# A change to a kernel

A Trainium2 kernel in raw Bass. Each change is traced through the code before it is run; then its result is given, and at the end why.

## The inputs

From the reference program:

~~~python
kernel_name = 'mk_gnn_preln_d4_gnn_r32_ba7d56'
~~~

The reference program's inputs, by name, type and shape:

~~~text
x: float32 [3125, 64]
src: int32 [53125]
dst: int32 [53125]
edge_attr_3: float32 [53125, 3]
edge_attr_64: float32 [53125, 64]
edge_weight: float32 [53125]
L0_gnn_W_self: float32 [64, 64]
L0_gnn_b_self: float32 [64]
L0_gnn_W_neigh: float32 [64, 64]
L0_gnn_b_neigh: float32 [64]
L1_gnn_Wd1: float32 [3, 64]
L1_gnn_bd1: float32 [64]
L1_gnn_g1: float32 [64]
L1_gnn_b1: float32 [64]
L1_gnn_Wd2: float32 [64, 64]
L1_gnn_bd2: float32 [64]
L1_gnn_g2: float32 [64]
L1_gnn_b2: float32 [64]
L1_gnn_W1: float32 [64, 64]
L1_gnn_W2: float32 [64, 64]
L1_gnn_W3: float32 [64, 64]
L2_gnn_u: float32 [16, 64]
L2_gnn_W1: float32 [128, 64]
L2_gnn_b1: float32 [64]
L2_gnn_g1: float32 [64]
L2_gnn_be1: float32 [64]
L2_gnn_W2: float32 [128, 64]
L2_gnn_b2: float32 [64]
L2_gnn_g2: float32 [64]
L2_gnn_be2: float32 [64]
~~~

## The kernel

This version passes the check below. Parts that the changes do not touch are left out, as marked.

~~~python
import numpy as np
import concourse.bass as bass
from concourse import mybir
from contextlib import ExitStack
F32 = mybir.dt.float32
BF16 = mybir.dt.bfloat16
I32 = mybir.dt.int32
U32 = mybir.dt.uint32
ALU = mybir.AluOpType
ACT = mybir.ActivationFunctionType
AX = mybir.AxisListType.X
N, D, E = 3125, 64, 53125
CH = 512
J = CH // 128
HALF = -(-E // (2 * CH)) * CH
NCH = HALF // CH
NIT = NCH // 2
B0 = E - HALF
OVER = HALF - B0
LASTA = CH - OVER
NB = -(-N // 128)
NBP = NB + 1
NPAIR = NBP // 2
NLAST = N - (NB - 1) * 128
NW = NBP * D
NV = NB * D
HR, HC = 125, E // 125
# ... lines 28 to 31 left out
def build(nc, T, out):
    ctx = ExitStack()
    with ctx:
# ... lines 35 to 37 left out
        def S(name, slot=None):
            key = name if slot is None else f"{name} [{slot}]"
            if key not in sems:
                sems[key] = ctx.enter_context(nc.semaphore(key.replace(" ", "_").strip("]").replace("[", "")))
            return sems[key]
        ring_unit = {
            "L0 msg made": 1, "L0 weight loaded": 16, "L1 w2 transposed": 1, "L1 split": 1, "d loaded": 16,
            "damp made": 1, "diff made": 1,  "ea loaded": 32,
            "ea product made": 1, "ea transposed": 1, "eaT copied": 1, "eu made": 1,
            "evacuated": 1, "expd made": 1, "hidden made": 1, "hidden summed": 1,
            "idx loaded": 16, "in transposed": 1,  "logits made": 1, "m carried": 1,
# ... lines 49 to 53 left out
        def past(n, each=1):
            return (n + 1) * each
        def n_chunks(before, n, each=1):
# ... lines 57 to 62 left out
            return n_chunks(layer, n, 16)
        def n_scanned(layer, n):
            return n_chunks(layer, n)
        def n_out_transposed(layer, n):
            return n_chunks(layer, n)
        def n_evacuated(layer, n):
            return n_chunks(layer, n)
# ... lines 70 to 83 stand in the diff
                "node bn ready", "x3 made", "h3 made", "x4 made"),
        }
        def stage(name):
            engine = next(e for e in stages if name in stages[e])
            return S(f"{engine} stages"), stages[engine].index(name) + 1
        def stage_of(name):
            counted.append(name)
            return stage(name)[0]
# ... lines 92 to 94 left out
        tab = [dram("table0", (NBP * 128, D)), dram("table1", (NBP * 128, 2 * D)),
               dram("table2", (NBP * 128, D)), dram("table3", (NBP * 128, D))]
        segs = [dram("scan0", (2 * HALF, D)), dram("scan1", (2 * HALF, 3 * D)),
                dram("scan2", (2 * HALF, D)), dram("scan3", (2 * HALF, D))]
        d_dram = dram("d_mlp", (128, HALF))
        keep = sb("keep", [128, HALF], BF16)
        arena = sb("arena", [128, HALF])
        x = sb("x", [128, NBP, D])
        hT = sb("hT", [128, NPAIR * 128])
        W = sb("W", [128, 12, 128])
        WSELF, WNEIGH, WD2, W1, W2, W3, W1A, W1B, W2A, W2B, WSELF_T, WNEIGH_T = range(12)
# ... lines 106 to 108 left out
        Wd1 = sb("Wd1", [X3 + 1, J * 2, D])
        bias0 = sb("bias0", [128, 2, D])
        ident = sb("ident", [128, 128])
        ones = sb("ones", [128, 128])
        upper = sb("upper", [128, 128])
        both = sb("both", [128, 128])
        small = sb("small", [128, 8, 32])
        rowidx = sb("rowidx", [128, NB], U32)
# ... lines 117 to 122 left out
        bnw = sb("bnw", [128, 2])
        bn = sb("bn", [128, 8])
        BROWS = 2 * 32 + 1
        brow = sb("brow", [BROWS, J * 2, D])
# ... lines 127 to 133 left out
        scanb = [sb(f"scan_ring{k}", [128, CH]) for k in range(2)]
        ostage = [sb(f"ostage{k}", [128, 2, J, D]) for k in range(2)]
        P = ctx.enter_context(nc.psum_tensor("psum", [128, 8, 512], F32))
        PF = P[:, :, :].rearrange("p b n -> p (b n)")
        def take(start):
            at = [start]
            def f(n):
                at[0] += n
                assert at[0] <= HALF
# ... lines 143 to 175 left out
        agg = a(NB * 3 * D)
        tabs = a(NBP * 2 * D).rearrange("p (b d) -> p b d", d=2 * D)
        w1n = a(NV).rearrange("p (b d) -> p b d", d=D)
        ea64 = [sb(f"ea64_{k}", [128, J, 2, D]) for k in range(2)]
        eaT = Gring[0][:, CH:2 * CH]
        def halves_of(arr, w=1):
            return bass.AP(tensor=arr.tensor, offset=0, ap=[[B0 * w, 2], [1, HALF * w]])
# ... lines 183 to 190 left out
        def events(i, first=False):
            return 0 if first else i * 4 - 2
        halves = (slice(0, 64), slice(64, 128))
        block = ctx.enter_context(nc.Block())
        @block.sync
        def _(sp):
            def load_idx(i, k):
                sp.dma_start(idx[k][:, :].rearrange("p (h j) -> p h j", h=2), chunk(T["src"], i, k)) \
                    .then_inc(S("idx loaded", k), 16)
            def first_idx():
                for k in range(2):
                    load_idx(0, k)
            def next_idx(layer, i, k):
                sp.wait_ge(S("gathered", k), n_gathered(layer, i + 1))
                load_idx(i + 1, k)
            for name, unit in ring_unit.items():
                for k in range(2):
                    sp.sem_inc(S(name, k), unit)
# ... lines 209 to 226 stand in the diff
            sp.dma_start(Wd1[X3:X3 + 1, :, :], T["L1_gnn_bd1"].partition_broadcast(J * 2).unsqueeze(0)) \
                .then_inc(S("weights loaded"), 16)
# ... lines 229 to 237 stand in the diff
                for k in range(2):
                    sp.dma_start(ea3[:, k * X3:(k + 1) * X3].rearrange("p (h x) -> p h x", h=2),
                                 chunk(T["edge_attr_3"], m, k, 3)).then_inc(S("x3 loaded"), 16)
            def load_weight(i, k):
                sp.dma_start(wgt[k].rearrange("p (h j) -> p h j", h=2), chunk(T["edge_weight"], i, k)) \
                    .then_inc(S("L0 weight loaded", k), 16)
            def load_dst(i):
                for hf in range(2):
                    vec = T["dst"][bass.ds(i * (2 * CH) + hf * B0, 2 * CH)]
                    sp.dma_start(dstb[halves[hf], 1:], vec.partition_broadcast(64)).then_inc(S("dst loaded"), 16)
            load_x3(0)
# ... lines 249 to 254 stand in the diff
            load_dst(1)
            def store_scan(layer, i, k):
                sp.wait_ge(S("evacuated", k), n_evacuated(layer, i + 1))
                sp.dma_start(scan_rows(layer, i, k), ostage[k][:, :, :, :].rearrange("p h j d -> p h (j d)")) \
                    .then_inc(S("scan stored", k), 16)
            def l0_body(i, first=False, later=2):
                for k in range(2):
                    if later:
                        next_idx(0, i, k)
                        sp.wait_ge(S("L0 msg made", k), past(i + 1))
# ... lines 265 to 267 left out
                if later == 2:
# ... lines 269 to 276 left out
            l0_body(NIT - 2, later=1)
            l0_body(NIT - 1, later=0)
            store_scan(0, NIT - 1, 1)
            def end_layer(layer):
                for k in range(2):
                    sp.wait_ge(S("gathered", k), n_gathered(layer, NIT))
                first_idx()
            end_layer(0)
            def tail_row(layer, w):
                for k in range(2):
                    sp.wait_ge(S("scan stored", k), n_scan_stored(layer, NIT))
                sp.dma_start(tail[:, 0:w], segs[layer][B0 - 1, :].partition_broadcast(128)) \
                    .then_inc(S("tail loaded", layer), 16)
# ... lines 290 to 293 left out
            node_table(1, "w3 copied", tabs)
            def load_d(i, k):
                sp.dma_start(dch[k], d_dram[:, at(i, k)]).then_inc(S("d loaded", k), 16)
# ... lines 297 to 319 left out
            sp.wait_ge(*stage("L0 merged"))
            tail_row(1, 3 * D)
            node_table(2, "w1a copied", tabs[:, :, 0:D])
            def load_ea(i, k):
                sp.wait_ge(S("ea transposed", k), past(i))
                for hf in range(2):
                    sp.dma_start(ea64[k][:, :, hf, :],
                                 T["edge_attr_64"][bass.ds(i * (2 * CH) + k * CH + hf * B0, CH), :]
                                 .rearrange("(p j) d -> p j d", j=J)).then_inc(S("ea loaded", k), 16)
# ... lines 329 to 338 left out
            sp.wait_ge(*stage("L1 merged"))
# ... lines 340 to 347 left out
            sp.wait_ge(*stage("L2 merged"))
# ... lines 349 to 352 left out
            sp.dma_start(out[(NB - 1) * 128:N, :], x[0:NLAST, NB - 1, :]).then_inc(S("out stored"), 16)
            sp.wait_ge(S("out stored"), 32)
        @block.gpsimd
        def _(pool):
            pool.memset(ident[:, :], 0.0).then_inc(S("consts begun"), 1)
            pool.memset(upper[:, :], 1.0).then_inc(S("consts begun"), 1)
            pool.iota(iota_i, [[1, 128]], base=0, channel_multiplier=0).then_inc(S("iota made"), 1)
            pool.wait_ge(S("consts begun"), 2)
            pool.affine_select(out=ident[:, :], in_=ident[:, :], compare_op=ALU.not_equal, fill=1.0, base=0,
                               pattern=[[-1, 128]], channel_multiplier=1).then_inc(S("ident made"), 1)
            pool.affine_select(out=upper[:, :], in_=upper[:, :], compare_op=ALU.is_ge, fill=0.0, base=0,
                               pattern=[[1, 128]], channel_multiplier=-1).then_inc(S("ident made"), 1)
            def gathers(layer, width, freed, freed_n=None):
                with pool.Fori(0, NIT) as i:
                    for k in range(2):
                        pool.wait_ge(S("table stored", layer), 16)
                        pool.wait_ge(S("idx loaded", k), n_idx_loaded(layer, i + 1))
                        pool.wait_ge(S(freed, k), (freed_n or past)(i))
                        pool.sem_inc(S("chunk cleared"), 1)
                        for j in range(J):
                            for hf in range(2):
                                q = hf * J + j
                                pool.indirect_dma_start(
                                    out=Gw(k, width)[:, j, hf, :], out_offset=None, in_=tab[layer],
                                    in_offset=bass.IndirectOffsetOnAxis(ap=idx[k][:, q:q + 1].bitcast(U32), axis=0)) \
                                    .then_inc(S("gathered", k), 16)
            def last_rows(layer, width):
                for k in range(2):
                    pool.wait_ge(S("scan stored", k), n_scan_stored(layer, NIT))
                for b in range(NB):
                    pool.indirect_dma_start(
                        out=agg[:, b * width:(b + 1) * width], out_offset=None, in_=segs[layer],
                        in_offset=bass.IndirectOffsetOnAxis(ap=rowidx[:, b:b + 1], axis=0)) \
                        .then_inc(S("last rows", layer), 16)
            gathers(0, D, "L0 msg made")
            pool.wait_ge(*stage("rowidx made"))
# ... lines 389 to 396 left out
        def _(pe):
            def to_channels(src, made, done, b=0):
                pe.wait_ge(*stage(made))
                for q in range(NPAIR):
                    last = nc.tensor.transpose(PF[:, b * 512 + q * 128:b * 512 + (q + 1) * 128],
                                               src[:, 2 * q:2 * q + 2, :].rearrange("p b d -> p (b d)"), ident[:, :])
                last.then_inc(stage_of(done), 1)
            def linear(rhs, b, done):
                for q in range(NPAIR):
                    last = nc.tensor.matmul(PF[:, b * 512 + q * 128:b * 512 + (q + 1) * 128],
                                            hT[:, q * 128:(q + 1) * 128], rhs, start=True, stop=True)
                last.then_inc(stage_of(done), 1)
            pe.wait_ge(S("ident made"), 2)
            pe.wait_ge(*stage("weights ready"))
            for n in range(2):
                last = nc.tensor.transpose(P[:, 0, n * 128:(n + 1) * 128], W[:, WSELF + n, :], ident[:, :])
# ... lines 413 to 421 stand in the diff
                                        one_b[0:HR, t * NB:(t + 1) * NB], start=(t == 0), stop=True,
                                        skip_group_check=True)
            last.then_inc(stage_of("first hist added"), 1)
            def x3_transposes(m, event=None):
                pe.wait_ge(S("x3 loaded"), (m + 1) * 32)
                if event is not None:
                    pe.wait_ge(S("gelu made"), past(event))
                for k in range(2):
                    last = nc.tensor.transpose(P[0:X3, 4, k * 128:(k + 1) * 128], ea3[:, k * X3:(k + 1) * X3],
                                               ident[:, :])
                last.then_inc(S("x3 transposed"), 1)
            def mlp1_products(m, first=False):
                pe.wait_ge(S("x3 copied"), m + 1)
                if not first:
                    pe.wait_ge(S("norms1 made"), m)
                for k in range(2):
                    last = nc.tensor.matmul(P[:, k, :], x3t[0:X3 + 1, k * 128:(k + 1) * 128],
                                            Wd1[:, :, :].rearrange("p r d -> p (r d)"), start=True, stop=True)
                last.then_inc(S("mlp1 made"), 1)
            def mlp2_products():
                for k in range(2):
                    nc.tensor.matmul(P[:, 2 + k, :], bones[0:BROWS, :], brow3[0:BROWS, :], start=True, stop=True)
                    for j in range(J):
                        last = nc.tensor.matmul(P[:, 2 + k, j * 128:(j + 1) * 128], y1[k][:, j::J], W[:, WD2, :],
                                                start=False, stop=True, skip_group_check=True)
                last.then_inc(S("mlp2 made"), 1)
            def norm_transpose(layer, k):
                for j in range(J):
                    last = nc.tensor.transpose(P[:, 4, j::J],
                                               mlp[layer][:, k * CH + j * 128:k * CH + (j + 1) * 128], ident[:, :])
                last.then_inc(S("norm transposed"), 1)
            def l0_in(i, k):
                pe.wait_ge(S("L0 msg made", k), past(i + 1))
                pe.wait_ge(S("scanned", 1 - k), n_scanned(0, i + k))
                for j in range(J):
                    last = nc.tensor.transpose(P[:, 5, j::J], msg[k][:, j * 128:(j + 1) * 128], ident[:, :])
                last.then_inc(S("in transposed", k), 1)
            def l0_out(i, k):
                pe.wait_ge(S("scanned", k), n_scanned(0, i + 1))
                pe.wait_ge(S("evacuated", 1 - k), n_evacuated(0, i + k))
                for j in range(J):
                    last = nc.tensor.transpose(P[:, 6, j * 128:(j + 1) * 128], scanb[k][:, j::J], ident[:, :])
                last.then_inc(S("out transposed", k), 1)
            def l0_hist(i):
                pe.wait_ge(S("onehots made"), i + 1)
                for t in range(HSTEP):
                    last = nc.tensor.matmul(P[:, 7, 0:NB], one_p[0:HR, t * 128:(t + 1) * 128],
                                            one_b[0:HR, t * NB:(t + 1) * NB], start=False, stop=True,
                                            skip_group_check=True)
                last.then_inc(S("hist added"), 1)
            def l0_body(i, first=False, more=True):
                g = events(i, first)
                if more:
                    x3_transposes(i + 1, g)
                    pe.wait_ge(S("x3 copied"), i + 2)
                else:
                    pe.wait_ge(S("gelu made"), past(g))
# ... lines 479 to 483 left out
                pe.wait_ge(S("gelu made"), past(g + 1))
# ... lines 485 to 487 left out
                pe.wait_ge(S("gelu made"), past(g + 2))
# ... lines 489 to 492 left out
                if not first:
                    pe.wait_ge(S("gelu made"), past(g + 3))
# ... lines 495 to 507 left out
            l0_out(NIT - 1, 1)
            pe.wait_ge(*stage("counts copied"))
            pe.wait_ge(S("evacuated", 1), n_evacuated(0, NIT))
            nc.tensor.matmul(P[:, 6, 0:NB], upper[:, :], small[:, 0, 0:NB], start=True, stop=True)
            nc.tensor.matmul(P[:, 6, 32:32 + NB], ones[:, :], small[:, 0, 0:NB], start=True, stop=True) \
                .then_inc(stage_of("prefix made"), 1)
            pe.wait_ge(S("norms2 made"), past(NIT))
# ... lines 515 to 524 stand in the diff
            linear(W[:, W3, :], 0, "w3 made")
            pe.wait_ge(*stage("w2 copied"))
            linear(W[:, W1, :], 4, "w1 made")
            pe.wait_ge(*stage("w3 copied"))
            pe.wait_ge(*stage("w1 copied"))
            def l1_out_m(i, k):
                pe.wait_ge(S("m scanned", k), past(i + 1))
                pe.wait_ge(S("m evacuated", 1 - k), past(i + k))
                for j in range(J):
                    last = nc.tensor.transpose(P[:, 2, j * 128:(j + 1) * 128], mrun[k][:, 1 + j:CH + 1:J], ident[:, :])
                last.then_inc(S("m transposed", k), 1)
            def l1_out(i, k):
                pe.wait_ge(S("scanned", k), n_scanned(1, i + 1))
                pe.wait_ge(S("evacuated", 1 - k), n_evacuated(1, i + k))
                for n, run in enumerate((srun[k], orun[k])):
                    for j in range(J):
                        last = nc.tensor.transpose(P[:, 3 + n, j * 128:(j + 1) * 128], run[:, j::J], ident[:, :])
                last.then_inc(S("out transposed", k), 1)
            def l1_body(i, first=False):
                for k in range(2):
                    pe.wait_ge(S("L1 split", k), past(i + 1))
                    pe.wait_ge(S("logits made", 1 - k), past(i + k))
                    for j in range(J):
                        last = nc.tensor.transpose(P[:, 0, j::J], part[k][:, j * 128:(j + 1) * 128], ident[:, :])
                    last.then_inc(S("L1 w2 transposed", k), 1)
                    pe.wait_ge(S("u made", 1 - k), past(i + k))
                    for j in range(J):
                        last = nc.tensor.transpose(P[:, 1, j::J], part[k][:, CH + j * 128:CH + (j + 1) * 128],
                                                   ident[:, :])
# ... lines 554 to 565 left out
            pe.wait_ge(*stage("h2T copied"))
            linear(W[:, W1A, :], 4, "w1a made")
            pe.wait_ge(*stage("w1a copied"))
            with pe.Fori(0, NIT) as i:
                for k in range(2):
                    pe.wait_ge(S("ea loaded", k), past(i + 1, 32))
                    pe.wait_ge(S("eaT copied", k), past(i))
                    for j in range(J):
                        last = nc.tensor.transpose(P[:, k, j::J], ea64[k][:, j, :, :].rearrange("p h d -> p (h d)"), ident[:, :])
                    last.then_inc(S("ea transposed", k), 1)
                    pe.wait_ge(S("eaT copied", k), past(i + 1))
                    pe.wait_ge(S("hidden made", k), past(i))
                    nc.tensor.matmul(P[:, 2 + k, :], W[:, W1B, :], eaT, start=True, stop=True) \
                        .then_inc(S("ea product made", k), 1)
                    pe.wait_ge(S("gathered", k), n_gathered(2, i + 1))
                    for j in range(J):
                        last = nc.tensor.matmul(P[:, 2 + k, j::J], pair(k, j), ident[:, :],
                                                start=False, stop=True, skip_group_check=True)
                    last.then_inc(S("hidden summed", k), 1)
            def combine(tag):
                for n, name in enumerate(("mean", "var")):
                    pe.wait_ge(*stage(f"{tag} {name} part made"))
                    nc.tensor.matmul(P[:, 7, n:n + 1], both[:, :], bn[:, 2 + n:3 + n], start=True, stop=True) \
                        .then_inc(stage_of(f"{tag} {name} summed"), 1)
            combine("edge bn")
            with pe.Fori(0, NIT) as i:
                for k in range(2):
                    pe.wait_ge(S("scanned", k), n_scanned(2, i + 1))
                    pe.wait_ge(S("evacuated", k), n_evacuated(2, i))
                    for j in range(J):
                        last = nc.tensor.transpose(P[:, k, j * 128:(j + 1) * 128], scanb[k][:, j::J], ident[:, :])
# ... lines 597 to 599 left out
            to_channels(tmp, "L2 merged", "agg2 transposed")
            pe.wait_ge(*stage("agg2T copied"))
            pe.wait_ge(*stage("edge bn ready"))
            for q in range(4):
                w = min(512, NPAIR * 128 - q * 512)
                nc.tensor.matmul(P[:, 4 + q, 0:w], W[:, W2A, :], hT[:, q * 512:q * 512 + w], start=True, stop=False)
                last = nc.tensor.matmul(P[:, 4 + q, 0:w], W[:, W2B, :], agg[:, q * 512:q * 512 + w],
                                        start=False, stop=True)
            last.then_inc(stage_of("z made"), 1)
            pe.wait_ge(*stage("z copied"))
            combine("node bn")
            pe.wait_ge(*stage("z activated"))
            for q in range(NPAIR):
                last = nc.tensor.transpose(PF[:, q * 128:(q + 1) * 128], agg[:, q * 128:(q + 1) * 128], ident[:, :])
            last.then_inc(stage_of("z transposed"), 1)
            pe.wait_ge(*stage("x3 made"))
            with pe.Fori(0, NIT) as i:
                for k in range(2):
                    pe.wait_ge(S("gathered", k), n_gathered(3, i + 1))
                    pe.wait_ge(S("scanned", k), n_scanned(3, i))
                    for j in range(J):
                        last = nc.tensor.transpose(P[:, 4 + k, j::J], pair(k, j), ident[:, :])
                    last.then_inc(S("in transposed", k), 1)
                    pe.wait_ge(S("scanned", k), n_scanned(3, i + 1))
                    pe.wait_ge(S("evacuated", k), n_evacuated(3, i))
                    for j in range(J):
                        last = nc.tensor.transpose(P[:, 6 + k, j * 128:(j + 1) * 128], scanb[k][:, j::J], ident[:, :])
# ... lines 627 to 633 stand in the diff
                    act.dma_start(cols[halves[hf], n:n + 1], T[name].rearrange("(p a) -> p a", a=1)) \
                        .then_inc(S("columns loaded"), 16)
            def copy(dst, src, need, done, scale=1.0):
                act.wait_ge(*stage(need))
                nc.scalar.activation(dst, src, ACT.Copy, scale=scale).then_inc(stage_of(done), 1)
            def evacuate(layer, i, k, bank):
                act.wait_ge(S("out transposed", k), n_out_transposed(layer, i + 1))
# ... lines 641 to 644 left out
            copy(W[:, WSELF_T:WNEIGH_T + 1, :].rearrange("p a d -> p (a d)"), P[:, 0, 0:256],
                 "L0 weights transposed", "L0 weights copied")
            copy(hT[:, :], PF[:, 0:NPAIR * 128], "h0 transposed", "h0T copied")
            def x3_copy(m):
                act.wait_ge(S("x3 transposed"), m + 1)
                nc.scalar.activation(x3t[0:X3, :], P[0:X3, 4, 0:256], ACT.Copy).then_inc(S("x3 copied"), 1)
            def squares(layer, n):
                act.wait_ge(S(f"mlp{layer + 1} made"), n + 1)
                nc.scalar.activation(square[layer], PF[:, layer * 2 * CH:(layer + 1) * 2 * CH], ACT.Square) \
                    .then_inc(S(f"squares{layer + 1} made"), 1)
            def gelu1(k, event):
                act.wait_ge(S("norm transposed"), event)
                nc.scalar.activation(y1[k], P[:, 4, :], ACT.Gelu, bias=cols[:, B1:B1 + 1],
                                     scale=cols[:, G1:G1 + 1]).then_inc(S("gelu made"), 1)
            def gelu2(k, event):
                act.wait_ge(S("norm transposed"), event)
                nc.scalar.activation(dout[:, k * CH:(k + 1) * CH], P[:, 4, :], ACT.Gelu, bias=cols[:, B2:B2 + 1],
                                     scale=cols[:, G2:G2 + 1]).then_inc(S("gelu made"), 1)
            def store_d(m, event):
                act.wait_ge(S("gelu made"), past(event))
                act.dma_start(d_dram[:, bass.ds(m * (2 * CH), 2 * CH)], dout).then_inc(S("d stored"), 16)
            def l0_body(i, first=False, more=True):
                g = events(i, first)
# ... lines 668 to 674 left out
                    evacuate(0, i - 1, 1, 6)
                if not first:
                    act.wait_ge(S("d stored"), past(i - 1, 16))
                    gelu2(0, g + 3)
                    gelu2(1, g + 4)
                    store_d(i - 1, g + 4)
                squares(1, i)
# ... lines 682 to 687 stand in the diff
            l0_body(NIT - 1, more=False)
            evacuate(0, NIT - 1, 1, 6)
            act.wait_ge(S("d stored"), past(NIT - 1, 16))
# ... lines 691 to 697 stand in the diff
            copy(tabs[:, :, 0:D], bank4, "w2 made", "w2 copied", scale=-1.0)
            copy(tabs[:, :, D:2 * D], bank0, "w3 made", "w3 copied")
            copy(w1n, bank4[:, 0:NB, :], "w1 made", "w1 copied")
            act.wait_ge(S("d stored"), past(NIT, 16))
            act.wait_ge(S("keep made"), past(NIT))
            def l1_evacuate_run(i, k, n):
# ... lines 704 to 745 left out
            nc.scalar.activation(tabs[:, 0:NB, :], tabs[:, 0:NB, :], ACT.Exp).then_inc(stage_of("merge factors made"), 1)
            copy(hT[:, :], PF[:, 0:NPAIR * 128], "h2 transposed", "h2T copied")
            copy(tabs[:, :, 0:D], bank4, "w1a made", "w1a copied")
            with act.Fori(0, NIT) as i:
                for k in range(2):
                    act.wait_ge(S("ea transposed", k), past(i + 1))
                    act.wait_ge(S("ea product made", 1 - k), past(i + k))
                    nc.scalar.activation(eaT, P[:, k, :], ACT.Copy).then_inc(S("eaT copied", k), 1)
# ... lines 754 to 760 left out
            act.wait_ge(*stage("edge bn ready"))
# ... lines 762 to 770 left out
            copy(agg[:, 0:NPAIR * 128], PF[:, 0:NPAIR * 128], "agg2 transposed", "agg2T copied")
            act.wait_ge(*stage("z made"))
            nc.scalar.activation(tabs[:, 0:NPAIR, :].rearrange("p b d -> p (b d)"), PF[:, 2048:2048 + NPAIR * 128],
                                 ACT.Identity, bias=cols[:, LB2:LB2 + 1]).then_inc(stage_of("z copied"), 1)
            act.wait_ge(*stage("node bn ready"))
            nc.scalar.activation(agg[:, 0:NPAIR * 128], tabs[:, 0:NPAIR, :].rearrange("p b d -> p (b d)"),
                                 ACT.Silu, bias=bn[:, 6:7], scale=bn[:, 5:6]).then_inc(stage_of("z activated"), 1)
# ... lines 778 to 781 left out
        def _(dve):
            v = nc.vector
            steps = [0]
            def step(ins):
                steps[0] += 1
                ins.then_inc(S("dve step"), 1)
                dve.wait_ge(S("dve step"), steps[0])
            def bc(colmat, w=D):
                return colmat.unsqueeze(2).to_broadcast([128, NB, w])
            def rsqrt(n, step, tuned=False):
# ... lines 792 to 794 left out
                step(v.tensor_scalar(res.bitcast(I32), t.bitcast(I32), -1.0, float(magic), ALU.mult, ALU.add))
                for c, m in (first, *[(0.5, 3.0)] * (1 if tuned else 2)):
                    step(v.scalar_tensor_tensor(t, res, -c, arg, ALU.mult, ALU.mult))
                    step(v.tensor_tensor(t, t, res, ALU.mult))
                    step(v.scalar_tensor_tensor(res, t, c * m, res, ALU.add, ALU.mult))
            def layernorm_relu(dst, done):
                xs, xc, hs = x[:, 0:NB, :], tmp[:, 0:NB, :], dst[:, 0:NB, :]
                s1, s2 = small[:, 1, 0:NB], small[:, 2, 0:NB]
                step(v.reduce_sum(s1, xs, axis=AX))
                step(v.tensor_scalar(s1, s1, 1.0 / D, None, ALU.mult))
                step(v.tensor_tensor(xc, xs, bc(s1), ALU.subtract))
                step(v.tensor_tensor(hs, xc, xc, ALU.mult))
                step(v.reduce_sum(s2, hs, axis=AX))
                step(v.tensor_scalar(rs[:, 0, 0:NB], s2, 1.0 / D, EPS, ALU.mult, ALU.add))
# ... lines 809 to 829 stand in the diff
                step(v.reduce_sum(s, m, axis=AX))
                step(v.tensor_scalar(s, s, 1.0 / D, None, ALU.mult))
                step(v.tensor_tensor(m, m, s.unsqueeze(2).to_broadcast(list(m.shape)), ALU.subtract))
            row = brow[:, :, :].rearrange("p r d -> p (r d)")
            step(v.memset(brow3[0:BROWS, :], 0.0))
            for n in range(3):
                step(v.tensor_copy(bpart[0:BROWS, :], row))
                step(v.tensor_copy(brow3[32 * n:32 * n + 1, :], bpart[32 * n:32 * n + 1, :]))
                step(v.tensor_copy(bres[0:BROWS, :], bpart[0:BROWS, :]))
                step(v.tensor_tensor(row, row, bres[0:BROWS, :], ALU.subtract))
# ... lines 840 to 852 stand in the diff
            step(v.tensor_scalar(dst_b[0:HR, :].bitcast(I32), dst_pm[0:HR, :], 7, None, ALU.arith_shift_right))
            step(v.tensor_scalar(dst_pm[0:HR, :], dst_pm[0:HR, :], 127, None, ALU.bitwise_and))
            step(v.tensor_copy(dst_p[0:HR, :], dst_pm[0:HR, :]))
            step(v.tensor_copy(dst_b[0:HR, :], dst_b[0:HR, :].bitcast(I32)))
            def onehots(first, n):
                for key, dst, w in ((dst_p, one_p, 128), (dst_b, one_b, NB)):
                    last = v.tensor_tensor(dst[0:HR, 0:n * w].rearrange("p (t c) -> p t c", c=w),
                                           key[0:HR, first].unsqueeze(2).to_broadcast([HR, n, w]),
                                           iota_f[0:HR, 0:w].unsqueeze(1).to_broadcast([HR, n, w]), ALU.is_equal)
# ... lines 862 to 867 stand in the diff
                name = f"norm{layer + 1} step"
                def norm_step(ins):
                    made[0] += 1
                    ins.then_inc(S(name), 1)
                    dve.wait_ge(S(name), n * 9 + made[0])
                r = slice(layer * 4 * J, (layer + 1) * 4 * J)
# ... lines 874 to 877 left out
                norm_step(v.tensor_scalar(rs[:, 0, r], rs[:, 2, r], 1.0 / D, EPS, ALU.mult, ALU.add))
# ... lines 879 to 882 left out
                v.tensor_tensor(mlp[layer].rearrange("p (r d) -> p r d", d=D),
                                PF[:, layer * 2 * CH:(layer + 1) * 2 * CH].rearrange("p (r d) -> p r d", d=D),
                                rs[:, 1, r].unsqueeze(2).to_broadcast([128, 4 * J, D]), ALU.mult) \
                    .then_inc(S(f"norms{layer + 1} made"), 1)
            def l0_message(i, k):
                dve.wait_ge(S("gathered", k), n_gathered(0, i + 1))
                dve.wait_ge(S("L0 weight loaded", k), past(i + 1, 16))
                dve.wait_ge(S("in transposed", k), n_in_transposed(0, i))
                v.tensor_tensor(msg[k].rearrange("p (j h d) -> p j h d", h=2, d=D), Gw(k, D),
                                wgt[k].rearrange("p (h j) -> p j h", h=2).unsqueeze(3)
                                .to_broadcast([128, J, 2, D]), ALU.mult).then_inc(S("L0 msg made", k), 1)
            def l0_scan(i, k):
# ... lines 895 to 897 left out
                v.tensor_tensor_scan(scanb[k][:, :], keep[:, at(i, k)], P[:, 5, :],
                                     scanb[1 - k][:, CH - 1:CH], ALU.mult, ALU.add).then_inc(S("scanned", k), 1)
            def compare(i):
                dve.wait_ge(S("dst loaded"), (i + 1) * 32)
# ... lines 902 to 905 left out
            def l0_body(i, first=False, more=True):
# ... lines 907 to 911 left out
                dve.wait_ge(S("hist added"), past(i))
                onehots(bass.ds(i * HSTEP + HPRE, HSTEP), HSTEP).then_inc(S("onehots made"), 1)
                if more:
                    norms(0, i + 1, events(i, first) + 2)
# ... lines 916 to 926 left out
            dve.wait_ge(S("hist added"), past(NIT))
            step(v.tensor_copy(cnt, P[:, 7, 0:NB]))
            dve.sem_inc(stage_of("counts copied"), 1)
            dve.wait_ge(*stage("prefix made"))
            step(v.tensor_copy(pre, P[:, 6, 0:NB]))
            step(v.tensor_copy(tot, P[:, 6, 32:32 + NB]))
            step(v.tensor_tensor_scan(incl, ones[:, 0:NB], tot, 0.0, ALU.mult, ALU.add))
            step(v.tensor_tensor(end, incl, tot, ALU.subtract))
            step(v.tensor_tensor(end, end, pre, ALU.add))
            step(v.tensor_scalar(ge, end, float(B0 + 1), None, ALU.is_ge))
            step(v.tensor_tensor(span[:, :], end, cnt, ALU.subtract))
            step(v.tensor_scalar(span[:, :], span[:, :], float(B0), None, ALU.is_lt))
            step(v.tensor_tensor(span[:, :], span[:, :], ge, ALU.mult))
            step(v.tensor_scalar(negspan[:, :], span[:, :], BIG, -BIG, ALU.mult, ALU.add))
            step(v.tensor_scalar(end, end, -1.0, 0.0, ALU.add, ALU.max))
            step(v.scalar_tensor_tensor(end, ge, float(OVER), end, ALU.mult, ALU.add))
            step(v.tensor_copy(rowidx[:, :], end))
            dve.sem_inc(stage_of("rowidx made"), 1)
            norms(1, NIT - 1)
            step(v.tensor_scalar(degpos[:, :], cnt, 0.0, None, ALU.is_gt))
            step(v.tensor_scalar(end, cnt, 1.0, None, ALU.max))
# ... lines 948 to 953 stand in the diff
                dve.wait_ge(S("tail loaded", layer), 16)
                step(v.tensor_tensor(dst, tail[:, 0:D].unsqueeze(1).to_broadcast([128, NB, D]), bc(span[:, :]), ALU.mult))
                step(v.tensor_tensor(dst, dst, aggs, ALU.add))
                step(v.tensor_tensor(dst, dst, bc(factor), ALU.mult))
            merge_sum(0, invdeg[:, :], tmp[:, 0:NB, :])
            step(v.memset(tmp[:, NB:NBP, :], 0.0))
            dve.sem_inc(stage_of("L0 merged"), 1)
            dve.wait_ge(*stage("neigh made"))
            step(v.tensor_tensor(x[:, 0:NB, :], x[:, 0:NB, :], PF[:, 2048:2048 + NV].rearrange("p (b d) -> p b d", d=D),
                                 ALU.add))
            layernorm_relu(h, "h1 made")
# ... lines 965 to 967 left out
            with dve.Fori(0, NIT) as i:
                for k in range(2):
                    dve.wait_ge(S("d loaded", k), past(i + 1, 16))
                    dve.wait_ge(S("L1 w2 transposed", k), past(i + 1))
                    v.tensor_tensor(soft[k][:, CH:2 * CH], P[:, 0, :], dch[k], ALU.add).then_inc(S("logits made", k), 1)
# ... lines 973 to 976 left out
                    v.tensor_tensor(val[k], P[:, 1, :], dch[k], ALU.add).then_inc(S("u made", k), 1)
# ... lines 978 to 980 left out
                    v.tensor_tensor_scan(mrun[k][:, 1:CH + 1], neg[k], soft[k][:, CH:2 * CH], mrun[k][:, 0:1],
                                         ALU.add, ALU.max).then_inc(S("m scanned", k), 1)
# ... lines 983 to 994 left out
                    v.tensor_tensor_scan(srun[k], damp, num, srun[1 - k][:, CH - 1:CH],
                                         ALU.mult, ALU.add).then_inc(S("s scanned", k), 1)
                    dve.wait_ge(S("eu made", k), past(i + 1))
                    dve.wait_ge(S("s scanned", k), past(i + 1))
                    v.tensor_tensor_scan(orun[k], damp, val[k], orun[1 - k][:, CH - 1:CH],
                                         ALU.mult, ALU.add).then_inc(S("scanned", k), 1)
            g = agg.rearrange("p (b d) -> p b d", d=3 * D)
            mB, sB, oB = g[:, :, 0:D], g[:, :, D:2 * D], g[:, :, 2 * D:3 * D]
            lA, lB, mx = tabs[:, 0:NB, 0:D], tabs[:, 0:NB, D:2 * D], tmp[:, 0:NB, :]
            def tail_bc(n):
                return tail[:, n * D:(n + 1) * D].unsqueeze(1).to_broadcast([128, NB, D])
            dve.wait_ge(S("last rows", 1), 16 * NB)
            dve.wait_ge(S("tail loaded", 1), 16)
            dve.wait_ge(*stage("w1 copied"))
            step(v.tensor_tensor(lA, tail_bc(0), bc(negspan[:, :]), ALU.add))
            step(v.tensor_tensor(lA, lA, w1n, ALU.add))
            step(v.tensor_tensor(lB, mB, w1n, ALU.add))
# ... lines 1012 to 1014 left out
            dve.sem_inc(stage_of("merge diffs made"), 1)
            dve.wait_ge(*stage("merge factors made"))
            for n, part in ((1, sB), (2, oB)):
                step(v.tensor_tensor(part, part, lB, ALU.mult))
                step(v.tensor_tensor(mx, tail_bc(n), lA, ALU.mult))
                step(v.tensor_tensor(part, part, mx, ALU.add))
            dve.sem_inc(stage_of("L1 merged"), 1)
# ... lines 1022 to 1024 left out
            step(v.tensor_tensor(x[:, 0:NB, :], x[:, 0:NB, :], oB, ALU.add))
# ... lines 1026 to 1033 left out
            def batchnorm(tag, wcol, gcol, bcol):
                share = bnw[:, wcol:wcol + 1]
                step(v.tensor_tensor(bn[:, 2:3], bn[:, 0:1], share, ALU.mult))
                dve.sem_inc(stage_of(f"{tag} mean part made"), 1)
# ... lines 1038 to 1041 left out
                step(v.tensor_tensor(bn[:, 7:8], bn[:, 7:8], bn[:, 1:2], ALU.add))
                step(v.tensor_tensor(bn[:, 3:4], bn[:, 7:8], share, ALU.mult))
                dve.sem_inc(stage_of(f"{tag} var part made"), 1)
                dve.wait_ge(*stage(f"{tag} var summed"))
                step(v.tensor_scalar(rs[:, 0, 0:1], P[:, 7, 1:2], EPS, None, ALU.add))
# ... lines 1047 to 1050 left out
                dve.sem_inc(stage_of(f"{tag} ready"), 1)
            batchnorm("edge bn", 0, LG1, LBE1)
            step(v.memset(scanb[1][:, CH - 1:CH], 0.0))
            with dve.Fori(0, NIT) as i:
                for k in range(2):
# ... lines 1056 to 1059 left out
                    v.tensor_tensor_scan(scanb[k][:, :], keep[:, at(i, k)], arena[:, at(i, k)],
                                         scanb[1 - k][:, CH - 1:CH], ALU.mult, ALU.add).then_inc(S("scanned", k), 1)
            merge_sum(2, invdeg[:, :], tmp[:, 0:NB, :])
            step(v.memset(tmp[:, NB:NBP, :], 0.0))
            dve.sem_inc(stage_of("L2 merged"), 1)
            dve.wait_ge(*stage("z copied"))
            z = tabs[:, 0:NPAIR, :].rearrange("p b d -> p (b d)")
            for n in range(3):
                step(v.bn_stats(stats[:, n * 6:(n + 1) * 6], z[:, n * 512:(n + 1) * 512]))
            step(v.bn_stats(stats[0:64, 18:24], z[0:64, 1536:1536 + NLAST]))
# ... lines 1070 to 1073 left out
            step(v.tensor_tensor(x[:, 0:NB, :], x[:, 0:NB, :], PF[:, 0:NV].rearrange("p (b d) -> p b d", d=D), ALU.add))
            dve.sem_inc(stage_of("x3 made"), 1)
            step(v.memset(h[:, NB:NBP, :], 0.0))
            layernorm_relu(h, "h3 made")
            step(v.memset(scanb[1][:, CH - 1:CH], 0.0))
            with dve.Fori(0, NIT) as i:
                for k in range(2):
# ... lines 1081 to 1083 left out
                    v.tensor_tensor_scan(scanb[k][:, :], keep[:, at(i, k)], P[:, 4 + k, :],
                                         scanb[1 - k][:, CH - 1:CH], ALU.mult, ALU.add).then_inc(S("scanned", k), 1)
            merge_sum(3, degpos[:, :], tmp[:, 0:NB, :])
            step(v.tensor_tensor(x[:, 0:NB, :], x[:, 0:NB, :], tmp[:, 0:NB, :], ALU.add))
            dve.sem_inc(stage_of("x4 made"), 1)
        for names in stages.values():
            assert [n for n in counted if n in names] == list(names)
def kernel(**inputs):
# ... lines 1092 to 1100 left out
    out = nc.dram_tensor("out_x", (N, D), F32, kind="ExternalOutput").ap()
    build(nc, args, out)
    return run(nc, [arrays], core_ids=[0]).results[0]["out_x"]
~~~

## The check

Each version is built for the chip and then run in the instruction-level simulator with its race detector on. The run must end, and the outputs must be finite and agree with the reference within bounds. A version can fail by a data race, a semaphore race, a deadlock, NaN or inf, wrong values, a read of memory that it has not written, or a refusal by the build. The simulator fills memory that was never written with NaN and refuses most reads of bytes that still belong to an earlier tile.

## Change 1, to the kernel above

~~~diff
--- before.py
+++ after.py
@@ -70,14 +70,14 @@
         def n_in_transposed(layer, n):
             return n_chunks((0, 1, None, 2)[layer], n)
         stages = {
-            "PE": ("L0 weights transposed", "h0 transposed", "self made", "first hist added",
+            "PE": ("L0 weights transposed", "h0 transposed", "first hist added",
                 "prefix made", "agg0 transposed", "neigh made", "h1 transposed", "w2 made", "w3 made",
                 "w1 made", "h2 transposed", "w1a made", "edge bn mean summed", "edge bn var summed",
                 "agg2 transposed", "z made", "node bn mean summed", "node bn var summed", "z transposed"),
             "ACT": ("L0 weights copied", "h0T copied", "agg0T copied", "h1T copied", "w2 copied", "w3 copied",
                 "w1 copied", "merge factors made", "h2T copied", "w1a copied", "agg2T copied", "z copied",
                 "z activated"),
-            "DVE": ("consts cleared", "h0 made", "weights ready", "x self added",
+            "DVE": ("x cleared", "consts cleared", "h0 made", "weights ready",
                 "first onehots made", "counts copied", "rowidx made", "rows indexed", "L0 merged", "h1 made",
                 "merge diffs made", "L1 merged", "h2 made", "edge bn mean part made", "edge bn var part made",
                 "edge bn ready", "L2 merged", "node bn mean part made", "node bn var part made",
@@ -209,18 +209,20 @@
             for name in ("hist added", "keep made", "gelu made", "norms2 made"):
                 sp.sem_inc(S(name), 1)
             sp.sem_inc(S("d stored"), 16)
-            sp.wait_ge(*stage("consts cleared"))
+            sp.wait_ge(*stage("x cleared"))
             sp.dma_start(x[:, 0:NB - 1, :], T["x"][0:(NB - 1) * 128, :].rearrange("(b p) d -> p b d", p=128)) \
                 .then_inc(S("x loaded"), 16)
             sp.dma_start(x[0:NLAST, NB - 1, :], T["x"][(NB - 1) * 128:N, :]).then_inc(S("x loaded"), 16)
+            first_idx()
             sp.dma_start(dst_pm[0:HR, :], T["dst"].rearrange("(p t) -> p t", p=HR)).then_inc(S("dst by row loaded"), 16)
+            sp.wait_ge(*stage("consts cleared"))
+            def load_blocks(done, matrices):
+                for sl in halves:
+                    for slot, m in matrices:
+                        sp.dma_start(W[sl, slot, sl], m).then_inc(S(done), 16)
+            load_blocks("weights loaded", ((WD2, T["L1_gnn_Wd2"]), (WSELF, T["L0_gnn_W_self"]),
+                                           (WNEIGH, T["L0_gnn_W_neigh"])))
             for half in range(2):
-                sl = halves[half]
-                for slot, m in ((WD2, T["L1_gnn_Wd2"]), (WSELF, T["L0_gnn_W_self"]), (WNEIGH, T["L0_gnn_W_neigh"]),
-                                (W1, T["L1_gnn_W1"]), (W2, T["L1_gnn_W2"]), (W3, T["L1_gnn_W3"]),
-                                (W1A, T["L2_gnn_W1"][0:D, :]), (W1B, T["L2_gnn_W1"][D:2 * D, :]),
-                                (W2A, T["L2_gnn_W2"][0:D, :]), (W2B, T["L2_gnn_W2"][D:2 * D, :])):
-                    sp.dma_start(W[sl, slot, sl], m).then_inc(S("weights loaded"), 16)
                 for j in range(J):
                     r = half * 3 * J + 3 * j
                     sp.dma_start(Wd1[r:r + 3, 2 * j + half, :], T["L1_gnn_Wd1"]).then_inc(S("weights loaded"), 16)
@@ -229,9 +231,6 @@
             for n in range(0, BROWS, 32):
                 sp.dma_start(brow[n:n + 1, :, :], T["L1_gnn_bd2"].partition_broadcast(J * 2).unsqueeze(0)) \
                     .then_inc(S("weights loaded"), 16)
-            for n, b in enumerate((T["L0_gnn_b_self"], T["L0_gnn_b_neigh"])):
-                sp.dma_start(bias0[:, n, :], b.partition_broadcast(128)).then_inc(S("weights loaded"), 16)
-            first_idx()
             sp.wait_ge(*stage("h0 made"))
             sp.dma_start(tab[0].rearrange("(b p) d -> p b d", p=128), h).then_inc(S("table stored", 0), 16)
             def load_x3(m):
@@ -249,6 +248,11 @@
             for k in range(2):
                 load_weight(0, k)
             load_dst(0)
+            for n, b in enumerate((T["L0_gnn_b_self"], T["L0_gnn_b_neigh"])):
+                sp.dma_start(bias0[:, n, :], b.partition_broadcast(128)).then_inc(S("later weights loaded"), 16)
+            load_blocks("later weights loaded", ((W1, T["L1_gnn_W1"]), (W2, T["L1_gnn_W2"]), (W3, T["L1_gnn_W3"]),
+                                                 (W1A, T["L2_gnn_W1"][0:D, :]), (W1B, T["L2_gnn_W1"][D:2 * D, :]),
+                                                 (W2A, T["L2_gnn_W2"][0:D, :]), (W2B, T["L2_gnn_W2"][D:2 * D, :])))
             sp.wait_ge(S("x3 transposed"), 1)
             load_x3(1)
             sp.wait_ge(S("keep made"), past(1))
@@ -413,9 +417,6 @@
             last.then_inc(stage_of("L0 weights transposed"), 1)
             pe.wait_ge(*stage("L0 weights copied"))
             to_channels(h, "h0 made", "h0 transposed")
-            pe.wait_ge(*stage("h0T copied"))
-            linear(W[:, WSELF_T, :], 4, "self made")
-            pe.wait_ge(*stage("x self added"))
             pe.wait_ge(*stage("first onehots made"))
             for t in range(HPRE):
                 last = nc.tensor.matmul(P[:, 7, 0:NB], one_p[0:HR, t * 128:(t + 1) * 128],
@@ -515,10 +516,17 @@
             for k in range(2):
                 pe.wait_ge(S("gelu made"), past(events(NIT) + k))
                 norm_transpose(1, k)
+            pe.wait_ge(S("later weights loaded"), 16 * 16)
+            pe.wait_ge(*stage("rows indexed"))
+            for q in range(NPAIR):
+                nc.tensor.matmul(PF[:, 2048 + q * 128:2048 + (q + 1) * 128], hT[:, q * 128:(q + 1) * 128],
+                                 W[:, WSELF_T, :], start=True, stop=True)
             to_channels(tmp, "L0 merged", "agg0 transposed")
             pe.wait_ge(*stage("agg0T copied"))
-            pe.wait_ge(*stage("rows indexed"))
-            linear(W[:, WNEIGH_T, :], 4, "neigh made")
+            for q in range(NPAIR):
+                last = nc.tensor.matmul(PF[:, 2048 + q * 128:2048 + (q + 1) * 128], agg[:, q * 128:(q + 1) * 128],
+                                        W[:, WNEIGH_T, :], start=False, stop=True, skip_group_check=True)
+            last.then_inc(stage_of("neigh made"), 1)
             to_channels(h, "h1 made", "h1 transposed")
             pe.wait_ge(*stage("h1T copied"))
             linear(W[:, W2, :], 4, "w2 made")
@@ -627,7 +635,7 @@
                     last.then_inc(S("out transposed", k), 1)
         @block.scalar
         def _(act):
-            act.wait_ge(*stage("consts cleared"))
+            act.wait_ge(*stage("h0 made"))
             for n, name in enumerate(("L1_gnn_bd1", "L1_gnn_g1", "L1_gnn_b1", "L1_gnn_bd2", "L1_gnn_g2", "L1_gnn_b2",
                                       "L2_gnn_b1", "L2_gnn_g1", "L2_gnn_be1", "L2_gnn_b2", "L2_gnn_g2", "L2_gnn_be2")):
                 for hf in range(2):
@@ -682,6 +690,7 @@
                 evacuate(0, i, 0, 6)
             x3_copy(0)
             squares(0, 0)
+            act.wait_ge(S("columns loaded"), 16 * 24)
             l0_body(0, first=True)
             with act.Fori(1, NIT - 1) as i:
                 l0_body(i)
@@ -691,7 +700,7 @@
             gelu2(0, events(NIT) + 1)
             gelu2(1, events(NIT) + 2)
             store_d(NIT - 1, events(NIT) + 2)
-            copy(hT[:, :], PF[:, 0:NPAIR * 128], "agg0 transposed", "agg0T copied")
+            copy(agg[:, 0:NPAIR * 128], PF[:, 0:NPAIR * 128], "agg0 transposed", "agg0T copied")
             copy(hT[:, :], PF[:, 0:NPAIR * 128], "h1 transposed", "h1T copied")
             bank4 = PF[:, 2048:2048 + NW].rearrange("p (b d) -> p b d", d=D)
             bank0 = PF[:, 0:NW].rearrange("p (b d) -> p b d", d=D)
@@ -809,21 +818,16 @@
                 rsqrt(slice(0, NB), step)
                 step(v.scalar_tensor_tensor(hs, xc, 0.0, bc(rs[:, 1, 0:NB]), ALU.max, ALU.mult))
                 dve.sem_inc(stage_of(done), 1)
-            for t in (x[:, :, :], W[:, :, :], Wd1[:, :, :], brow[:, :, :], h, both[:, :], scanb[1][:, :]):
+            step(v.memset(x[:, NB - 1:NBP, :], 0.0))
+            dve.sem_inc(stage_of("x cleared"), 1)
+            for t in (W[:, :, :], Wd1[:, :, :], brow[:, :, :], h[:, NB:NBP, :]):
                 step(v.memset(t, 0.0))
             dve.sem_inc(stage_of("consts cleared"), 1)
-            step(v.memset(ones[:, :], 1.0))
-            for hf, (ne, nn) in zip(halves, ((B0, 64 * 0 + (NPAIR - 1) * 128 + NLAST), (HALF, (NPAIR - 1) * 128))):
-                step(v.memset(bnw[hf, 0:1], ne / E))
-                step(v.memset(bnw[hf, 1:2], nn / N))
             dve.wait_ge(S("x loaded"), 32)
             layernorm_relu(h, "h0 made")
+            step(v.memset(ones[:, :], 1.0))
             dve.wait_ge(S("ident made"), 2)
-            for hf in halves:
-                for hg in halves:
-                    step(v.tensor_copy(both[hf, hg], ident[hf, hf]))
-            dve.wait_ge(S("weights loaded"), 16 * 34)
-            dve.wait_ge(S("columns loaded"), 16 * 24)
+            dve.wait_ge(S("weights loaded"), 16 * 18)
             for m, s in ((Wd1[:, :, :], small[0:X3 + 1, 3, 0:2 * J]),
                          (brow[:, :, :], small[0:BROWS, 5, 0:2 * J]),
                          (W[:, WD2, :].rearrange("p (a d) -> p a d", d=D), small[:, 4, 0:2])):
@@ -840,13 +844,6 @@
             step(v.memset(bones[0:BROWS, :], 1.0))
             step(v.memset(x3t[0:32, :], 1.0))
             dve.sem_inc(stage_of("weights ready"), 1)
-            dve.wait_ge(*stage("self made"))
-            step(v.tensor_tensor(x[:, 0:NB, :], x[:, 0:NB, :], PF[:, 2048:2048 + NV].rearrange("p (b d) -> p b d", d=D),
-                                 ALU.add))
-            for n in range(2):
-                step(v.tensor_tensor(x[:, 0:NB, :], x[:, 0:NB, :],
-                                     bias0[:, n, :].unsqueeze(1).to_broadcast([128, NB, D]), ALU.add))
-            dve.sem_inc(stage_of("x self added"), 1)
             dve.wait_ge(S("iota made"), 1)
             dve.wait_ge(S("dst by row loaded"), 16)
             step(v.tensor_copy(iota_f, iota_i))
@@ -862,6 +859,7 @@
                 return last
             onehots(slice(0, HPRE), HPRE).then_inc(stage_of("first onehots made"), 1)
             step(v.memset(dstb[:, 0:1], -1))
+            step(v.memset(scanb[1][:, CH - 1:CH], 0.0))
             dve.wait_ge(*stage("first hist added"))
             def norms(layer, n, transposed=None):
                 made = [0]
@@ -948,6 +946,16 @@
             step(v.reciprocal(end, end))
             step(v.tensor_tensor(invdeg[:, :], degpos[:, :], end, ALU.mult))
             dve.sem_inc(stage_of("rows indexed"), 1)
+            for hf, (ne, nn) in zip(halves, ((B0, (NPAIR - 1) * 128 + NLAST), (HALF, (NPAIR - 1) * 128))):
+                step(v.memset(bnw[hf, 0:1], ne / E))
+                step(v.memset(bnw[hf, 1:2], nn / N))
+            for hf in halves:
+                for hg in halves:
+                    step(v.tensor_copy(both[hf, hg], ident[hf, hf]))
+            dve.wait_ge(S("later weights loaded"), 16 * 16)
+            for n in range(2):
+                step(v.tensor_tensor(x[:, 0:NB, :], x[:, 0:NB, :],
+                                     bias0[:, n, :].unsqueeze(1).to_broadcast([128, NB, D]), ALU.add))
             aggs = agg[:, 0:NV].rearrange("p (b d) -> p b d", d=D)
             def merge_sum(layer, factor, dst):
                 dve.wait_ge(S("last rows", layer), 16 * NB)
~~~

### Trace

1. Hunks in order.
 - Stage lists: "self made" and "x self added" go. "x cleared" is put first in DVE.
 - SP: x loads wait on "x cleared". `first_idx()` and the `dst_pm` load move up. "weights loaded" keeps three matrices. Biases and seven matrices go to the new "later weights loaded".
 - PE: the early self product (banks 4 to 7) goes. At the end of layer 0 it is written to banks 4 to 7, and the neighbour product is added with `start=False`.
 - ACT: column loads wait on "h0 made". A wait for 16 * 24 is added. agg0T goes to `agg[:, 0:NPAIR * 128]`.
 - DVE: smaller memsets; `ones`, `bnw`, `both`, `scanb[1]` and the biases move.

2. Constants: N = 3125 gives NB = 25, NBP = 26, NPAIR = 13, NLAST = 53. E = 53125 gives HALF = 26624, NCH = 52, NIT = 26.

3. Do the new counts match? "weights loaded": 2 * 3 matrices, 2 * 4 Wd1 rows, 1 bd1 row, and brow at 0, 32, 64, which is 6 + 8 + 1 + 3 = 18. "later weights loaded": 2 biases plus 2 * 7 is 16. Old total 34 = 18 + 16. Both waits ask for the full count.

4. Does the smaller clearing leave NaN? x blocks 0 to 23 come whole from DMA; block 24 has 53 rows loaded and the rest cleared; block 25 is cleared. The partial-block load follows the "x cleared" wait. For `h`, `layernorm_relu` fills 0:NB and the memset fills block 25. `both` loses its memset, but four `tensor_copy` calls over halves by halves cover all of it. `scanb[1]` needs only column CH - 1 as the first scan's seed, and that is set after the first onehots on the engine that scans. All bytes are written before use.

5. Moved writers. `ones` is written before "weights ready", which PE passes before using it. `bnw` and `both` are set after "rows indexed", before `combine` waits on "edge bn mean part made". The W loads still follow `sp.wait_ge(*stage("consts cleared"))`. `dst_pm` no longer follows that wait; its placement is in left-out lines, so no claim is made about an alias.

6. `cols`: DVE loses its wait for 16 * 24, and ACT gains it before `l0_body(0, first=True)`, the first gelu. DVE reads columns only in batch norm, far behind ACT's later increments. This holds.

7. PE loses its "h0T copied" wait. Bank 0 is next written by `mlp1_products`, after `pe.wait_ge(S("x3 copied"), m + 1)`. ACT runs `x3_copy(0)` after the hT copy, so bank 0 is free and hT is complete. hT is not overwritten before the self product, because agg0T now goes to `agg` and the h1T copy follows "neigh made".

8. agg0T in `agg`: 1664 of 4800 columns. `merge_sum(0, ...)` has read `agg[:, 0:1600]` before "L0 merged", on which the transposes wait. Columns 1600 to 1663 may share arena bytes with something, but the layout is left out.

9. Now the self product. It writes `PF[:, 2048 + q * 128:...]`, so q = 0 to 3 is bank 4, 4 to 7 bank 5, 8 to 11 bank 6, and 12 the start of bank 7. Who used bank 4 last? `norm_transpose(1, k)` writes `P[:, 4, j::J]`, and `gelu2(k, event)` on ACT reads `P[:, 4, :]`. Is the last gelu over?

10. Count "gelu made". The ring start gives 1. The first body adds two gelus, bodies 1 to 25 four each: 102. Then `gelu2(0, events(NIT) + 1)` and `gelu2(1, events(NIT) + 2)` are numbers 103 and 104. events(26) = 102. PE waits `past(102 + k)`: 103 for k = 0, meaning 102 gelus done, and 104 for k = 1, meaning number 103 is done. It then runs `norm_transpose(1, 1)`, which releases gelu number 104. Nothing makes PE wait for 105.

11. Could the two new waits cover it? `pe.wait_ge(S("later weights loaded"), 16 * 16)` counts SP loads issued early. `pe.wait_ge(*stage("rows indexed"))` is DVE: after `norms(1, NIT - 1)` come `degpos`, `max`, `reciprocal`, `invdeg` and the increment. That norms call must finish before PE's last norm transposes, since PE waits `norms2 made` at past(NIT) first; it cannot contain a wait for gelu 104. The printed steps after it contain no wait on ACT. So neither wait orders PE behind gelu 104.

12. What did the old code have? PE ran `to_channels(tmp, "L0 merged", ...)`, which writes banks 0 to 3, then `pe.wait_ge(*stage("agg0T copied"))`. ACT makes that copy after both gelus and the d store, so bank 4 was free when `linear(..., 4, "neigh made")` began. In the new code the self product stands before that wait. Engines are ordered only by semaphores, so the q = 0 matmul can overwrite bank 4 while ACT still reads it for `dout[:, CH:2 * CH]`. The Trainium skill's PSUM page says TensorE writing and ScalarE reading one bank in the same quadrant collide, with wrong data read. The schedule favours the overlap too: four small DVE steps follow the norms, while ACT has two 512-wide gelus left.

13. Other banks of the self product: bank 6 held the prefix, read by DVE before "rows indexed", and bank 7 the histogram, read before "counts copied". These are ordered. Bank 5 was last used by `l0_in`, read by scans before them. Only bank 4 is open.

14. Does the accumulation hold? Each self matmul has `start=True`. The PSUM page says `first_mm` clears written-bits for the whole 2 KiB bank in the quadrants it writes. In bank 4, q = 1 clears q = 0's bits, and so on, so after q = 3 only columns 384 to 511 keep set bits. Then the neighbour matmul with `start=False` overwrites for q = 0, 1, 2 and adds only for q = 3, 7, 11 and 12. The self term is lost for ten of the thirteen block pairs. The values stay finite and x would be wrong.

15. The remaining part: bias adds to x on DVE wait for "later weights loaded" and precede the "neigh made" add, so they are ordered. Stage order in code matches the lists, with "x cleared" first and "weights ready" followed by "first onehots made".

16. Ranking: two faults. The unordered pair on bank 4, gelu 104 against the first self matmul, exists on every schedule for a detector that follows semaphores, and it is reached before any output is compared. The lost self term would give wrong values only at the end. The forecast is a data race.

Verdict before the run: it fails with a data race (chance of passing: 2 in 100).

### Result

The version failed with a data race.

~~~text
PsumBankConflict: PSUM bank conflict (core 0): Activation READ(psum) and the earlier PE WRITE(psum) both use PSUM bank 4, partitions 0-31, and nothing orders them: the earlier instruction is PE instruction #1642 and engine Activation is only synchronized with PE instructions through #1638.
Prior Instruction I-1417 :  PE Matmult out=[dt.float32@psum_set+2432:[[4096, 128], [1, 128]]] in=[dt.float32@W_set+1280:[[1536, 128], [1, 128]], dt.float32@hT_set+384:[[1664, 128], [1, 128]]] start_tensor_calc=True stop_tensor_calc=True tile_size=(128, 128) tile_position=(0, 0) 
Current Instruction I-1949 : ACT Activation wait:S[norm_transposed]>=104 out=[dt.float32@arena_set+6978:[[26624, 128], [1, 512]]] in=[dt.float32@psum_set+2048:[[4096, 128], [1, 512]], dt.float32@cols_set+5:[[12, 128], [1, 1]], dt.float32@cols_set+4:[[12, 128], [1, 1]], 0] func=ActivationFunctionType.Gelu  update:S[gelu_made]++1
~~~

## Trying a fix

Steps 9 to 12 found it: the PE write at psum 2432 is the self product's q = 3, and the ACT read behind `norm_transposed` >= 104 is the last `gelu2`. PE needs `gelu made` 105. Step 14's lost sums also need one `start` per bank.

~~~diff
--- before.py
+++ after.py
@@ -517,9 +517,10 @@
                 pe.wait_ge(S("gelu made"), past(events(NIT) + k))
                 norm_transpose(1, k)
+            pe.wait_ge(S("gelu made"), past(events(NIT) + 2))
             pe.wait_ge(S("later weights loaded"), 16 * 16)
             pe.wait_ge(*stage("rows indexed"))
             for q in range(NPAIR):
                 nc.tensor.matmul(PF[:, 2048 + q * 128:2048 + (q + 1) * 128], hT[:, q * 128:(q + 1) * 128],
-                                 W[:, WSELF_T, :], start=True, stop=True)
+                                 W[:, WSELF_T, :], start=(q % 4 == 0), stop=True, skip_group_check=True)
             to_channels(tmp, "L0 merged", "agg0 transposed")
             pe.wait_ge(*stage("agg0T copied"))
~~~

`past(events(NIT) + 2)` is 105: the ring's 1 plus all 104 gelus, the last of which needs only transposes PE has already issued, so no deadlock. Products 0, 4, 8 and 12 clear banks 4 to 7; the other self products find clear bits and overwrite, and every neighbour product then adds. The remaining risk is columns 1600 to 1663 of `agg`, whose arena neighbours are left out; that weighs little against a pass. Chance of passing: 88 in 100.

The patched version passed the check.

The patched version passed in the simulator; it was not run on a chip. Waiting for 105 cures the race and keeps the merged product, but banks 5 to 7 wait too. The `start` hunk was not run alone. "needs only transposes" is too narrow: ACT reaches gelu 104 after `act.wait_ge(S("d stored"), past(NIT - 1, 16))` too. That store depends on nothing behind the new wait, so "no deadlock" stands.

## Why change 1 failed

The deciding rule is on the Trainium skill's PSUM page: a TensorE write at the same time as a ScalarE read of one bank and quadrant raises PSUM_COLLISION, and the read mostly returns wrong data. Before the change, `pe.wait_ge(*stage("agg0T copied"))` stood ahead of the late bank 4 write.

The kernel's result on a chip could be wrong whenever the two overlap, or whenever the matmul's write comes before the gelu's read, as it did in this run.

The second fault's rule is on the same page: `first_mm` clears written-bits over the whole bank in the quadrants written, and a later matmul without it overwrites where a bit is clear. Before the change nothing was accumulated across the two products: DVE added the self product to x before "neigh made" reused the banks.

The trace in hindsight. Steps 10 to 12 decided it: 102 gelus before the tail, PE waits of 103 and 104, and none for 105. The count of 102 gelus itself rested in part on left-out body lines; the patched version, which waits for 105 and ends, is consistent with it.

Step 14 is false in one number: "ten of the thirteen block pairs". By its own list q = 3, 7, 11 and 12 keep their bits, so nine are lost. That second fault was not reached in the failing run, and no run had it alone. The PSUM page's `first_mm` rule supports it if `start=True` sets that flag. The patched version sets `start` once per bank and its values agree with the reference.

The arena doubts of steps 5 and 8 rested on left-out lines. The patched version keeps both placements and passed, so the check found no harm from either; the layout itself stays unseen.

To carry over. When a matmul is moved ahead of a wait, find the last accesses by other engines to each PSUM bank it writes, and check that the remaining waits cover them, by their own increments or by later ones ordered after them, allowing for a semaphore's starting value. When a product is added with `start=False`, check whether later `start=True` matmuls in the same bank and quadrants cleared the bits of the columns it should add to.
